# A change to a kernel

A Trainium2 kernel in raw Bass. Each change is traced through the code before it is run; then its result is given, and at the end why.

## The inputs

The reference program's inputs, by name, type and shape:

~~~text
x: float32 [128, 128, 512]
adj: bool [128, 128, 128]
L0_gnn_map_w: float32 [512, 512]
L0_gnn_map_b: float32 [512]
L0_gnn_q_w: float32 [512, 512]
L0_gnn_q_b: float32 [512]
L0_gnn_k_w: float32 [512, 512]
L0_gnn_k_b: float32 [512]
L0_gnn_gcn_map_w: float32 [512, 512]
L0_gnn_gcn_map_b: float32 [512]
L0_gnn_gcn_W: float32 [64, 64]
L1_gnn_Wq: float32 [512, 256]
L1_gnn_Wk: float32 [512, 256]
L1_gnn_Wv: float32 [512, 256]
L1_gnn_Wo: float32 [256, 512]
L1_gnn_bo: float32 [512]
~~~

## The kernel

This version passes the check below. Parts that the changes do not touch are left out, as marked.

~~~python
import math
from contextlib import ExitStack
import concourse.bass as bass
from concourse import mybir
F32 = mybir.dt.float32
U32 = mybir.dt.uint32
BF16 = mybir.dt.bfloat16
F16 = mybir.dt.float16
U8 = mybir.dt.uint8
ALU = mybir.AluOpType
ACT = mybir.ActivationFunctionType
AX_X = mybir.AxisListType.X
AX_XY = mybir.AxisListType.XY
RED = bass.bass_isa.ReduceOp
P = 128
# ... lines 16 to 18 left out
M, M_OUT, V, V_OUT, Q, K, LQ, LK, WO, LV, LV_OUT = range(11)
SCALED = 11
BLOCKED = 1e30
# ... lines 22 to 32 left out
UNITS = (
    (("s1a", -4), ("s1b", -4), ("m01", 2), ("m23", 2), ("wo", -5), ("va", 2), ("lv", -4), ("vb", 3)),
    (("q01", 1), ("o1e", -5), ("q23", 1), ("o1o", -4), ("norm", 1), ("unused", B_MAX), ("k01", 1), ("lq", -3), ("k23", 1), ("nt", 1),
     ("lk", -3), ("wo", -5)),
)
# ... lines 38 to 61 stand in the diff
    units = {}
    def __init__(self, n, i, graphs):
        self.n, self.i, self.graphs = n, i, graphs
        self.late = n >= graphs - LATE
        self.odd = n % 2
    def at(self, f):
        if self.i is None:
            return f(self.n)
        rate = f(self.n + UNROLL) - f(self.n)
        assert f(self.n) > 0 or rate == 0
        return f(self.n) + self.i * rate if rate else f(self.n)
# ... lines 73 to 76 left out
    def unit(self, name, back=0):
        return self.units[self.n - back, name]
FIRST_SLOT = -6
FIRST_MIXED = 0
# ... lines 81 to 84 left out
        return
    engine.wait_ge(sem, count)
def settle(engine, sem, loop):
# ... lines 88 to 97 stand in the diff
    H = D // gcn_W.shape[0]
    DK = D // H
    C = D // P
    INNER = Wq.shape[1]
# ... lines 102 to 107 left out
    Slot.units = place_units(B)
    with ExitStack() as ctx:
        def sb(name, shape, dt=F32):
            return ctx.enter_context(nc.sbuf_tensor(name, shape, dt))
        def sem(name):
            return ctx.enter_context(nc.semaphore(name))
        w_m = [sb(f"w_m_{s}", [P, C, D], F16) for s in ("hi", "lo")]
        w_q = [sb(f"w_q_{s}", [P, C, D], F16) for s in ("hi", "lo")]
        w_k = [sb(f"w_k_{s}", [P, C, D], F16) for s in ("hi", "lo")]
        w_v = [sb(f"w_v_{s}", [P, C, D], F16) for s in ("hi", "lo")]
        w_lq = [sb(f"w_lq_{s}", [P, C, INNER], F16) for s in ("hi", "lo")]
        w_lk = [sb(f"w_lk_{s}", [P, C, INNER], F16) for s in ("hi", "lo")]
# ... lines 120 to 160 left out
        h1_hl = sb("h1_hl", [P, 2, 2, D], F16)
# ... lines 162 to 168 left out
        q_sb, k_sb = qk_sb[:, 0], qk_sb[:, 1]
        q_hl, k_hl = qk_hl[:, 0], qk_hl[:, 1]
# ... lines 171 to 193 left out
        lq_hl = sb("lq_hl", [P, 2, C1, 2 * P], F16)
        lk_hl = sb("lk_hl", [P, 2, C1, 2 * P], F16)
# ... lines 196 to 215 left out
        norm = sb("norm", [P, 2 * H])
# ... lines 217 to 224 left out
        s_ps = ctx.enter_context(nc.psum_tensor("s_ps", [P, 2, 4, P], F32))
        c_ps = ctx.enter_context(nc.psum_tensor("c_ps", [P, 2, 4 * P], F32))
        unit_ps = ctx.enter_context(nc.psum_tensor("unit_ps", [P, BANKS, 4 * P], F32))
# ... lines 228 to 247 left out
        lw_done = sem("lw_done")
        x_in = [sem(f"x_in{i}") for i in range(2)]
        a_in = [sem(f"a_in{i}") for i in range(4)]
        xres_in = [sem(f"xres_in{i}") for i in range(2)]
        h_in = sem("h_in")
        h1_in = sem("h1_in")
        et_in = sem("et_in")
        et_last = sem("et_last")
        p1_in = [sem(f"p1_in{i}") for i in range(2)]
        o1_in = [sem(f"o1_in{i}") for i in range(2)]
        y_out = [sem(f"y_out{i}") for i in range(2)]
        unit_full = sem("unit_full")
        unit_out = [sem(f"unit_out{i}") for i in range(BANKS)]
        s_full = sem("s_full")
# ... lines 262 to 283 left out
        e_hi = sem("e_hi")
        e_lo = sem("e_lo")
# ... lines 286 to 293 left out
        q_hi = sem("q_hi")
        q_lo = sem("q_lo")
        k_hi = sem("k_hi")
# ... lines 297 to 328 left out
        PREP = ([("turn_m", c) for c in range(C)] + [("turn_gcn", 0), ("top_m", 0), ("top_m", 1)]
# ... lines 330 to 335 left out
        def prep_at(kind, part=0):
            full = PREP.index((kind, part)) + 1
# ... lines 338 to 346 left out
        def _(sp):
# ... lines 348 to 369 left out
            def turn_o1(s):
                if s.has(-5):
                    sp.wait_ge(o1_lo, s.at(lambda t: t - 5 + 1))
                    settle(sp, settled_sp, s.i)
                    if s.has(-7):
                        sp.wait_ge(unit_full, s.unit("wo", back=2).full)
# ... lines 376 to 379 left out
            def turn_h1(s):
                if s.has(-2):
                    sp.wait_ge(h1_lo, s.at(lambda t: t - 2 + 1))
                    settle(sp, settled_sp, s.i)
                    back = 3 if s.odd else 2
                    if s.has(-4 - back):
                        sp.wait_ge(unit_full, s.unit("lv", back=back).full)
                    settle(sp, settled_sp, s.i)
                    sp.dma_start_transpose(h1_t[:, (s.n - 2) // 2 % 2, s.n % 2].rearrange("p s c n -> p (s c) n"),
                                           h1_hl[:, s.n % 2].rearrange("p s n -> p (s n)")).then_inc(h1_in, 16)
            def turn_p1(s, behind):
                if s.has(-behind):
                    sp.wait_ge(p1_lo, s.at(lambda t: t - behind + 1))
                    settle(sp, settled_sp, s.i)
                    if s.has(-behind - 2):
                        sp.wait_ge(unit_full, s.unit("o1e" if behind == 4 else "o1o", back=1).full)
# ... lines 396 to 399 left out
            def turn_e(s, part, ready):
                if s.has(0):
                    sp.wait_ge(ready, s.at(lambda t: t + 1))
                    settle(sp, settled_sp, s.i)
                    wait(sp, av_full, s.at(lambda t: t if t != B - 1 else t - 1))
                    settle(sp, settled_sp, s.i)
                    sp.dma_start_transpose(ec_of(s)[:, part], e_hl_of(s)[:, part].rearrange("p h n -> p (h n)")).then_inc(
                        et_last if s.n == B - 1 else et_in, 16)
# ... lines 408 to 414 left out
            def load_residual(s):
                if s.has(0):
                    wait(sp, x1_done, s.at(lambda t: t - 1))
                    settle(sp, settled_sp, s.i)
                    sp.dma_start(xres[:, s.n % 2, :], x[s.graph(0)]).then_inc(xres_in[s.n % 2], 16)
            def store(s):
                if s.has(-5):
                    u = s.unit("wo")
                    sp.wait_ge(unit_out[u.bank], u.before + 1)
                    settle(sp, settled_sp, s.i)
                    sp.dma_start(out[s.graph(-5)], ybuf[:, s.n % 2, :]).then_inc(y_out[s.n % 2], 16)
            def turn_x(s):
                for a in range(2):
                    if s.has(3 + a):
                        sp.wait_ge(h_lo, s.at(lambda t: t + 3 + a + 1))
                        settle(sp, settled_sp, s.i)
                        if s.has(0):
                            sp.wait_ge(unit_full, s.unit("vb", back=3).full)
# ... lines 433 to 442 left out
            def slot(s):
# ... lines 444 to 453 left out
                else:
# ... lines 455 to 460 left out
                    turn_e(s, 1, e_lo)
                    store(s)
                    turn_p1(s, 3)
            load_x(Slot(-5, None, B))
            load_columns(st_map, map_w, map_in)
            load_first_weights()
            first = Slot(-3, None, B)
            turn_x(first)
            load_adj(first)
            load_x(first)
            load_other_weights()
# ... lines 472 to 501 stand in the diff
            store(e)
            turn_o1(g)
            store(f)
            store(g)
            for i in range(2):
                sp.wait_ge(y_out[i], 16 * (B // 2))
        @block.gpsimd
        def _(pool):
# ... lines 510 to 538 left out
            def h1_lower(s):
                if s.has(-2):
                    pool.wait_ge(h1_hi, s.at(lambda t: t - 2 + 1))
                    a = s.n % 2
                    nc.gpsimd.tensor_tensor(h1_hl[:, a, 1, :], h1_sb[:, a, :], h1_hl[:, a, 0, :],
                                            ALU.subtract).then_inc(h1_lo, 1)
            def result_base(s, a=0):
                if s.has(a - 5):
                    wait(pool, y_out[(s.n + a) % 2], s.at(lambda t: 16 * ((t + a - 5) // 2)))
                    nc.gpsimd.tensor_tensor(ybuf[:, (s.n + a) % 2, :], x1[:, (s.n + a - 5) % 8, :], bias_o[:, :],
                                            ALU.add).then_inc(y_base, 1)
            def o1_lower(s, behind):
                if s.has(-behind):
                    pool.wait_ge(o1_hi, s.at(lambda t: t - behind + 1))
                    b = (s.n - behind) % 2
                    nc.gpsimd.tensor_tensor(o_hl[:, b, 1, :], o1_sb[:, b, :], o_hl[:, b, 0, :], ALU.subtract).then_inc(o1_lo, 1)
            def p1_lower(s, behind):
                if s.has(-behind):
                    pool.wait_ge(p1_hi, s.at(lambda t: t - behind + 1))
                    b = (s.n - behind) % 2
                    nc.gpsimd.tensor_tensor(p1_hl[:, b, 1], p1_sb[:, b], p1_hl[:, b, 0], ALU.subtract).then_inc(p1_lo, 1)
            def e_lower(s):
                if s.has(0):
                    pool.wait_ge(e_hi, s.at(lambda t: t + 1))
                    nc.gpsimd.tensor_tensor(e_hl[:, 1], e_sb[:, :, :], e_hl[:, 0], ALU.subtract).then_inc(e_lo, 1)
# ... lines 564 to 576 left out
            def q_lower(s, half):
                if s.has(1):
                    pool.wait_ge(q_hi, s.at(lambda t: t + 1 + half + 1))
# ... lines 580 to 586 stand in the diff
                    wait(pool, x1_done, s.at(lambda t: t - 2))
# ... lines 588 to 593 stand in the diff
                        pool.wait_ge(unit_out[u.bank], u.before + 1)
                    settle(pool, settled_pool, s.i)
                    nc.gpsimd.tensor_scalar(block1[:, s.n % 4, :], adj_in[:, s.n % 4, :], -1.0, BLOCKED, ALU.add,
                                            ALU.mult).then_inc(blocked1, 1)
            def squares_last(s):
                if s.has(1):
                    pool.wait_ge(sq_rest_done, s.at(lambda t: (t + 1) // 2 + 1))
                    nc.gpsimd.tensor_tensor(sq_parts[2], sq_rest[:, :, :], sq_parts[1], ALU.subtract).then_inc(sq_last_done, 1)
            def norm_rows(s):
                if s.has(1):
                    u = s.unit("norm")
                    pool.wait_ge(unit_out[u.bank], u.before + 1)
                    nc.gpsimd.tensor_tensor(norm[:, :], sq_sum[:, :], plus_half[:, :], ALU.pow).then_inc(norm_done, 1)
                    if s.has(-1):
                        pool.wait_ge(unit_full, s.unit("nt", back=2).full)
# ... lines 609 to 621 left out
            def norm_l1(s):
# ... lines 623 to 643 left out
                    pool.wait_ge(ln0_step, before + 3)
                    nc.gpsimd.tensor_tensor(shift0[:, :], nm0[:, :], rstd0[:, :], ALU.mult).then_inc(ln0_step, 1)
            def slot(s):
# ... lines 647 to 653 stand in the diff
                    norm_rows(s)
                    q_lower(s, 1)
                    e_lower(s)
                    result_base(s)
                    norm_l1(s)
                    o1_lower(s, 4)
# ... lines 660 to 666 stand in the diff
                    m_lower(s)
                    p1_lower(s, 3)
                    norm_l1(s)
                    norm_l0(s)
            norm_l0(Slot(-4, None, B))
            x_lower(Slot(-3, None, B))
# ... lines 673 to 675 left out
            early, before_0 = Slot(-2, None, B), Slot(-1, None, B)
            norm_l0(early)
            m_lower(early)
# ... lines 679 to 719 stand in the diff
            def exp_rows(e, neg, heads, done, sums=None):
                for h in range(heads):
                    if sums is None:
# ... lines 723 to 727 left out
            def scores_exp(s):
                if s.has(0):
                    wait(act, den_done, s.at(lambda t: t - 1))
                    act.wait_ge(mx_done, s.at(lambda t: t + 1))
                    nc.scalar.activation(neg_mx[:, :], mx[:, :], ACT.Copy, bias=LOG_EXP_SCALE, scale=-SCALE).then_inc(neg_mx_done, 1)
                    act.wait_ge(neg_mx_done, s.at(lambda t: t + 1))
                    exp_rows(e_of(s), neg_mx[:, :], H, e_done, row_sum[:, s.n % 2, :])
            def l1_exp(s, behind):
# ... lines 736 to 742 left out
                    wait(act, p1_in[b], s.at(lambda t: 16 * ((t - behind) // 2)))
                    nc.scalar.activation(p1_hl[:, b, 0], p1_sb[:, b], ACT.Copy).then_inc(p1_hi, 1)
# ... lines 745 to 751 stand in the diff
                if s.has(ahead):
                    u = s.unit(name)
                    act.wait_ge(unit_out[u.bank], u.before + 1)
                    wait(act, av_full, s.at(lambda t: t + ahead - 3))
                    nc.scalar.activation(v_sb[:, 0, (s.n + ahead) % 4, :, 0:DK],
                                         v_rows_sb[:, s.n % 2 + ahead - 2, :].rearrange("p (h d) -> p h d", h=H),
                                         ACT.Copy).then_inc(v_hi, 1)
            def lv_upper(s):
                if s.has(-4):
                    u = s.unit("lv")
                    act.wait_ge(unit_full, u.full)
                    if s.has(-7):
                        act.wait_ge(unit_full, s.unit("o1o", back=3).full)
# ... lines 765 to 768 left out
            def h1_rows(s):
                if s.has(-1):
                    a = (s.n - 1) % 2
                    act.wait_ge(ln1_step, s.at(lambda t: 4 * t))
                    wait(act, h1_lo, s.at(lambda t: t - 2))
                    nc.scalar.activation(h1_sb[:, a, :], x1[:, (s.n - 1) % 8, :], ACT.Relu, bias=shift1[:, 0:1],
                                         scale=rstd1[:, 0:1]).then_inc(h1_done, 1)
            def h1_upper(s):
                if s.has(-1):
                    a = (s.n - 1) % 2
                    act.wait_ge(h1_done, s.at(lambda t: t))
                    wait(act, h1_in, s.at(lambda t: 16 * (t - 2)))
                    nc.scalar.activation(h1_hl[:, a, 0, :], h1_sb[:, a, :], ACT.Copy).then_inc(h1_hi, 1)
# ... lines 782 to 792 left out
            def o1_upper(s, behind):
                if s.has(-behind):
                    u = s.unit("o1e" if behind == 5 else "o1o")
                    act.wait_ge(unit_out[u.bank], u.before + 1)
                    b = (s.n - behind) % 2
                    wait(act, o1_in[b], s.at(lambda t: 16 * ((t - behind) // 2)))
                    nc.scalar.activation(o_hl[:, b, 0, :], o1_sb[:, b, :], ACT.Copy).then_inc(o1_hi, 1)
            def qk_upper(s, name, src, dst, half, done):
                if s.has(1):
                    u = s.unit(f"{name}{2 * half}{2 * half + 1}")
                    act.wait_ge(unit_out[u.bank], u.before + 1)
                    wait(act, s_full, s.at(lambda t: t + 1))
                    c = slice(2 * half, 2 * half + 2)
                    nc.scalar.activation(dst[:, 0, c, :], src[:, c, :], ACT.Copy).then_inc(done, 1)
            def squares(s):
                if s.has(2):
                    u = s.unit("m23")
                    act.wait_ge(unit_out[u.bank], u.before + 1)
                    if s.has(0):
                        act.wait_ge(unit_full, s.unit("norm", back=1).full)
                    nc.scalar.activation(sq_t[:, :, :], m_sb[:, :, :], ACT.Square).then_inc(squared, 1)
            def m_upper(s):
                if s.has(2):
                    b = (s.n + 2) // 2 % 2
                    u = s.unit("m23")
                    act.wait_ge(unit_out[u.bank], u.before + 1)
                    wait(act, c_full, s.at(lambda t: t))
                    nc.scalar.activation(m_hl[:, b, 0], m_sb[:, :, :], ACT.Copy).then_inc(m_hi, 1)
            def lqk_upper(s, name, dst, k):
                if s.has(-3):
                    u = s.unit(name)
                    act.wait_ge(unit_full, u.full)
                    if s.has(-5):
                        act.wait_ge(unit_full, s.unit("s1b", back=1).full)
                    nc.scalar.activation(dst[:, 0].rearrange("p c n -> p (c n)"), unit_ps[:, u.bank, :], ACT.Copy,
                                         scale=unscale[:, k:k + 1]).then_inc(lqk_hi, 1)
# ... lines 829 to 857 left out
            def split_upper(kind, dst, c, k, scaled):
                ps, _, _, full = prep_at(kind, c)
                act.wait_ge(scale_done, scaled)
                act.wait_ge(prep_full, full)
# ... lines 862 to 868 left out
            early, before_0 = Slot(-2, None, B), Slot(-1, None, B)
# ... lines 870 to 893 left out
            for c in range(3):
                split_upper("turn_k", w_k, c, K, 4)
            qk_upper(before_0, "q", q_sb, q_hl, 0, q_hi)
            split_upper("turn_k", w_k, 3, K, 4)
# ... lines 898 to 901 left out
            qk_upper(before_0, "q", q_sb, q_hl, 1, q_hi)
            v_upper(early, "va", 2)
            v_upper(early, "vb", 3)
            qk_upper(before_0, "k", k_sb, k_hl, 0, k_hi)
# ... lines 906 to 939 stand in the diff
        def _(dve):
            def scores_mask(s):
                if s.has(0):
# ... lines 943 to 953 stand in the diff
            def gate(s):
                if s.has(0):
# ... lines 956 to 961 left out
            def e_lower(s):
                if s.has(0):
                    dve.wait_ge(e_hi, s.at(lambda t: t + 1))
                    nc.vector.tensor_tensor(e_hl_of(s)[:, 1], e_of(s), e_hl_of(s)[:, 0], ALU.subtract).then_inc(e_lo, 1)
            def l1_mask(s, behind):
                if s.has(-behind):
                    b = (s.n - behind) % 2
                    u = s.unit("s1a" if behind == 4 else "s1b")
                    dve.wait_ge(unit_full, s.unit("s1b").full)
# ... lines 971 to 973 left out
                    nc.vector.tensor_tensor(
# ... lines 975 to 977 left out
                        ALU.add).then_inc(unit_out[u.bank], 1)
            def l1_max(s, behind):
                if s.has(-behind):
                    b = (s.n - behind) % 2
                    u = s.unit("s1a" if behind == 4 else "s1b")
                    dve.wait_ge(unit_out[u.bank], u.before + 1)
                    wait(dve, neg_lmx_done, s.at(lambda t: t - behind - 1))
                    nc.vector.tensor_reduce(lmx[:, b, :], p1_sb[:, b], AX_X, ALU.max).then_inc(lmx_done, 1)
            def features(s, name, dst, c0, factor, bias):
                u = s.unit(name)
                dve.wait_ge(unit_full, u.full)
                nc.vector.scalar_tensor_tensor(
                    out=dst[:, c0:c0 + 2, :], in0=unit_ps[:, u.bank, :].rearrange("p (c n) -> p c n", c=2), scalar=factor,
                    in1=bias[:, c0:c0 + 2].unsqueeze(2).broadcast_to([P, 2, 2 * P]), op0=ALU.mult,
                    op1=ALU.add).then_inc(unit_out[u.bank], 1)
# ... lines 993 to 997 left out
            def q_features(s, half):
                if s.has(1):
                    wait(dve, q_lo, s.at(lambda t: t + 1 - 1 + half))
                    features(s, f"q{2 * half}{2 * half + 1}", q_sb, 2 * half, qk_factor[:, 0:1], col_qb)
            def k_features(s, half):
                if s.has(1):
                    features(s, f"k{2 * half}{2 * half + 1}", k_sb, 2 * half, qk_factor[:, 1:2], col_kb)
            def k_lower(s, half):
                if s.has(1):
                    dve.wait_ge(k_hi, s.at(lambda t: t + 1 + half + 1))
                    c = slice(2 * half, 2 * half + 2)
                    nc.vector.tensor_tensor(k_hl[:, 1, c, :], k_sb[:, c, :], k_hl[:, 0, c, :], ALU.subtract).then_inc(k_lo, 1)
            def v_features(s, name, a):
                if s.has(2 + a):
                    u = s.unit(name)
                    dve.wait_ge(unit_full, u.full)
                    wait(dve, v_lo, s.at(lambda t: t + a + 1))
                    nc.vector.scalar_tensor_tensor(out=v_rows_sb[:, a, :], in0=unit_ps[:, u.bank, :], scalar=v_scale[:, 0:1],
                                                   in1=bias_v[:, :], op0=ALU.mult, op1=ALU.add).then_inc(unit_out[u.bank], 1)
            def lv_lower(s):
                if s.has(-4):
# ... lines 1019 to 1021 left out
                    nc.vector.scalar_tensor_tensor(
# ... lines 1023 to 1025 left out
                        op1=ALU.subtract).then_inc(unit_out[u.bank], 1)
            def lqk_lower(s, name, dst, k, n):
                if s.has(-3):
                    u = s.unit(name)
                    dve.wait_ge(lqk_hi, s.at(lambda t: t - 3 + n + 1))
                    nc.vector.scalar_tensor_tensor(
                        out=dst[:, 1].rearrange("p c n -> p (c n)"), in0=unit_ps[:, u.bank, :], scalar=unscale[:, k:k + 1],
                        in1=dst[:, 0].rearrange("p c n -> p (c n)"), op0=ALU.mult,
                        op1=ALU.subtract).then_inc(unit_out[u.bank], 1)
# ... lines 1035 to 1044 left out
            def o1_rows(s, behind):
                if s.has(-behind):
                    u = s.unit("o1e" if behind == 5 else "o1o")
                    dve.wait_ge(unit_full, u.full)
# ... lines 1049 to 1053 left out
                    nc.vector.tensor_tensor(
                        o1_sb[:, (s.n - behind) % 2, :].rearrange("p (h d) -> p h d", h=H1), o1[:, :, 0:DH],
                        inverse.unsqueeze(2).broadcast_to([P, H1, DH]), ALU.mult).then_inc(unit_out[u.bank], 1)
            def norm_sums(s):
                if s.has(1):
                    u = s.unit("norm")
                    dve.wait_ge(unit_full, u.full)
                    wait(dve, norm_done, s.at(lambda t: (t + 1) // 2))
                    nc.vector.tensor_scalar(sq_sum[:, :], unit_ps[:, u.bank, 0:2 * H], least_norm[:, 0:1],
                                            THRESHOLD, ALU.max, ALU.mult).then_inc(unit_out[u.bank], 1)
# ... lines 1064 to 1067 left out
            def threshold_rows(s):
                if s.has(1):
                    u = s.unit("nt")
                    dve.wait_ge(unit_full, u.full)
                    wait(dve, c_full, s.at(lambda t: t + 1))
                    nc.vector.tensor_copy(norm_t[:, :], unit_ps[:, u.bank, 0:P])
                    nc.vector.tensor_tensor(norm_r[:, :, :, :].rearrange("p g c n -> p (g c) n"),
                                            unit_ps[:, u.bank, P:2 * P].unsqueeze(1).broadcast_to([P, 2 * C, P]),
                                            norm_mask[:, :].unsqueeze(2).broadcast_to([P, 2 * C, P]),
                                            ALU.mult).then_inc(unit_out[u.bank], 1)
            def attended(s):
# ... lines 1079 to 1101 left out
            def x1_stats(s):
# ... lines 1103 to 1110 left out
            def result(s):
                if s.has(-5):
                    u = s.unit("wo")
                    dve.wait_ge(unit_full, u.full)
                    dve.wait_ge(y_base, s.at(lambda t: t - 4))
                    nc.vector.scalar_tensor_tensor(out=ybuf[:, s.n % 2, :], in0=unit_ps[:, u.bank, :], scalar=y_scale[:, 0:1],
                                                   in1=ybuf[:, s.n % 2, :], op0=ALU.mult,
                                                   op1=ALU.add).then_inc(unit_out[u.bank], 1)
# ... lines 1119 to 1166 left out
            def peaks(kind, n, k):
                ps, _, _, full = prep_at(kind, 0)
                dve.wait_ge(prep_full, full)
                nc.vector.tensor_reduce(peak[0:n, k:k + 1], ps[0:n, 0:P], AX_X, ALU.max).then_inc(peak_done, 1)
            def tops(kind):
                ps, out, _, full = prep_at(kind, 1)
                dve.wait_ge(prep_full, full)
# ... lines 1174 to 1189 left out
            def root_powers(cols, given, step):
                nc.vector.tensor_scalar(limit[:, cols], given, SQUARE_MIN, None, ALU.max).then_inc(limit_step, 1)
# ... lines 1192 to 1196 left out
            def scale_m():
# ... lines 1198 to 1203 left out
                dve.sem_inc(scale_done, 1)
                dve.sem_inc(out, 1)
# ... lines 1206 to 1213 left out
            def scale_v():
# ... lines 1215 to 1217 left out
                dve.sem_inc(out, 1)
# ... lines 1219 to 1234 left out
                dve.sem_inc(scale_done, 1)
            def scale_q():
                top, out = tops("top_q")
                root_powers(slice(Q, Q + 1), top[:, 0:1], 24)
                scales(slice(Q, Q + 1), 27)
                dve.sem_inc(out, 1)
# ... lines 1241 to 1243 left out
                dve.sem_inc(scale_done, 1)
            def scale_k():
# ... lines 1246 to 1248 left out
                dve.sem_inc(out, 1)
# ... lines 1250 to 1252 left out
                dve.sem_inc(scale_done, 1)
            def tops_l():
# ... lines 1255 to 1257 left out
                dve.sem_inc(out, 1)
            def scale_l():
# ... lines 1260 to 1272 left out
                dve.sem_inc(scale_done, 1)
# ... lines 1274 to 1285 left out
            early, before_0 = Slot(-2, None, B), Slot(-1, None, B)
# ... lines 1287 to 1292 left out
            ps, out, _, full = prep_at("turn_gcn")
            dve.wait_ge(prep_full, full)
            nc.vector.tensor_copy(gcn_bd_t[:, :], ps[:, 0:P]).then_inc(out, 1)
            peaks("top_m", C + 1, 0)
# ... lines 1297 to 1302 left out
            for c in range(C):
                split_lower("turn_m", w_m, c, M, 0)
                if c == 1:
# ... lines 1306 to 1314 stand in the diff
            scale_q()
            split_lower("make_v", w_v, 3, V, C)
            square_rest(early)
            ps, out, _, full = prep_at("bias_v")
            dve.wait_ge(prep_full, full)
# ... lines 1320 to 1322 left out
            peaks("top_k", 1, 3)
            for c in range(3):
                split_lower("turn_q", w_q, c, Q, 2 * C)
# ... lines 1326 to 1331 left out
            q_features(before_0, 0)
            split_lower("turn_k", w_k, 3, K, 3 * C)
            q_features(before_0, 1)
            norm_sums(before_0)
            k_features(before_0, 0)
            peaks("top_l", 4, 4)
            k_lower(before_0, 0)
            tops_l()
            k_features(before_0, 1)
            k_lower(before_0, 1)
            dve.wait_ge(ones_in, ONES)
# ... lines 1343 to 1391 stand in the diff
        def _(pe):
            pe.wait_ge(consts, 7)
            def start_prep(kind, c=0):
# ... lines 1395 to 1407 left out
            def gather_top(kind, first, n):
                nc.tensor.transpose(start_prep(kind, 0)[0:n, 0:P], largest[:, first:first + n], ident[:, :]).then_inc(prep_full, 1)
# ... lines 1410 to 1425 left out
            def start_unit(s, name):
                u = s.unit(name)
                wait(pe, unit_out[u.bank], u.before)
                if u.last and u.last[1] == "s1a":
                    both = s.units[u.last[0], "s1b"]
                    pe.wait_ge(unit_out[both.bank], both.before + 1)
                return unit_ps[:, u.bank]
# ... lines 1433 to 1447 left out
            def row_pairs(outs, mv, st, cols, last=True):
                for c in range(len(outs[0])):
                    for n, (a, b) in enumerate(((0, 0), (0, 1), (1, 0))):
                        for half in range(2):
                            r = slice(half * DK, (half + 1) * DK)
                            ins = nc.tensor.matmul(outs[half][c], st[r, a, c, cols], mv[r, b, c, cols],
                                                   start=n == 0 and (last or c == 0), stop=last and n == 2)
                return ins
            def columns(g):
                return slice(g * P, (g + 1) * P)
            def scores(s):
# ... lines 1459 to 1464 stand in the diff
            def cosines(s):
                if s.has(0):
                    wait(pe, ec_done, s.at(lambda t: t))
                    parts = m_hl[:, s.n // 2 % 2]
                    row_pairs([[c_ps[:, a, c * P:(c + 1) * P] for c in range(C)] for a in range(2)], parts, parts,
                              columns(s.n % 2), last=False)
                    u = s.unit("nt", back=1 + s.n % 2)
                    pe.wait_ge(unit_out[u.bank], u.before + 1)
# ... lines 1473 to 1477 left out
            def l1_scores(s):
                if s.has(-4):
                    u = s.unit("lk", back=1)
                    pe.wait_ge(unit_out[u.bank], u.before + 1)
                    banks = [start_unit(s, "s1a"), start_unit(s, "s1b")]
# ... lines 1483 to 1486 left out
            def weighted_sums(s):
                if s.has(-1):
                    pe.wait_ge(et_last if s.n == B else et_in, 32 if s.n == B else s.at(lambda t: 32 * t))
# ... lines 1490 to 1498 left out
            def norms(s):
# ... lines 1500 to 1509 left out
            def turn_norms(s):
                if s.has(1):
                    pe.wait_ge(norm_split, s.at(lambda t: 2 * ((t + 1) // 2 + 1)))
                    ps = start_unit(s, "nt")
                    nc.tensor.matmul(ps[:, 0:P], norm_parts[:, 0:P], ident16[:, :], start=True, stop=True)
                    nc.tensor.matmul(ps[:, P:2 * P], norm_parts[:, 2 * H:2 * H + P], ident16[:, :], start=True,
                                     stop=True).then_inc(unit_full, 1)
            def l1_sums(s, behind):
                if s.has(-behind):
                    g = s.n - behind
                    pe.wait_ge(p1_in[g % 2], s.at(lambda t: 16 * ((t - behind) // 2 + 1)))
                    if behind == 5:
                        u = s.unit("lv", back=1)
                        pe.wait_ge(unit_out[u.bank], u.before + 1)
# ... lines 1524 to 1530 left out
            def output(s):
                if s.has(-5):
                    b = (s.n - 5) % 2
                    pe.wait_ge(o1_in[b], s.at(lambda t: 16 * ((t - 5) // 2 + 1)))
                    ps = start_unit(s, "wo")
                    rows(ps, w_o, o_t[:, b]).then_inc(unit_full, 1)
# ... lines 1537 to 1540 left out
            def qk_part(s, name, w, half):
# ... lines 1542 to 1555 left out
            def l1_values(s):
                if s.has(-4):
                    ps = start_unit(s, "lv")
                    for a in range(2):
                        ins = rows(ps[:, a * INNER:(a + 1) * INNER], w_lv, h1_t[:, (s.n - 4) // 2 % 2, a])
                    ins.then_inc(unit_full, 1)
            def lqk_part(s, name, w):
                if s.has(-3):
                    pe.wait_ge(h1_in, s.at(lambda t: 16 * (t - 1)))
                    features(s, name, w, 0, h1_t[:, (s.n - 3) // 2 % 2])
            def slot(s):
                if s.n == 3:
                    pe.wait_ge(lw_done, len(st_l))
                scores(s)
                cosines(s)
                if s.odd:
                    qk_part(s, "q", w_q, 0)
                    l1_sums(s, 5)
                    qk_part(s, "q", w_q, 1)
                    weighted_sums(s)
                    l1_sums(s, 4)
                    norms(s)
                    qk_part(s, "k", w_k, 0)
# ... lines 1579 to 1592 left out
            early, before_0 = Slot(-2, None, B), Slot(-1, None, B)
# ... lines 1594 to 1626 left out
            qk_part(before_0, "q", w_q, 0)
            turn("turn_k", st_k, 3)
            qk_part(before_0, "q", w_q, 1)
            norms(before_0)
            evicted("turn_k")
            qk_part(before_0, "k", w_k, 0)
            pe.wait_ge(square_sum, 2 + len(st_l))
            gather_top("top_l", L_FIRST, 4)
            qk_part(before_0, "k", w_k, 1)
            spread_top("top_l", 4, 4)
            pe.wait_ge(ones_in, ONES)
# ... lines 1638 to 1672 stand in the diff
    import numpy as np
    import concourse.bacc as bacc
    from concourse.bass_utils import run_bass_kernel_spmd
# ... lines 1676 to 1688 left out
~~~

## The check

Each version is built for the chip and then run in the instruction-level simulator with its race detector on. The run must end, and the outputs must be finite and agree with the reference within bounds. A version can fail by a data race, a semaphore race, a deadlock, NaN or inf, wrong values, a read of memory that it has not written, or a refusal by the build. The simulator fills memory that was never written with NaN and refuses most reads of bytes that still belong to an earlier tile.

## Change 1, to the kernel above

~~~diff
--- before.py
+++ after.py
@@ -38,24 +38,26 @@
 BANKS = 4
 PREP_BANKS = 4
 LATE = 2
+WRITTEN_OUT = 3
 LATE_UNITS = (
-    (-2, "s1a"), (-2, "s1b"), (-2, "wo"), (-2, "lv"), (-1, "lq"), (-1, "lk"), (0, "lv"), (-1, "o1e"), (0, "s1a"), (0, "s1b"),
-    (-1, "o1o"), (1, "lq"), (1, "lk"), (-1, "wo"), (2, "s1a"), (2, "s1b"), (1, "o1e"), (1, "o1o"), (0, "wo"), (2, "lv"),
-    (1, "wo"), (3, "o1e"), (2, "wo"), (3, "o1o"), (3, "wo"), (4, "wo"),
+    (-3, "q01"), (-3, "o1e"), (-3, "q23"), (-3, "o1o"), (-3, "norm"), (-3, "k01"), (-3, "k23"), (-3, "nt"), (-3, "wo"),
+    (-1, "last_a"), (-1, "last_b"), (-3, "lq"), (-3, "lk"), (-2, "lv"), (-2, "s1a"), (-2, "s1b"), (-2, "wo"), (-1, "lq"), (-1, "lk"),
+    (0, "lv"), (-1, "o1e"), (-1, "o1o"), (0, "s1a"), (0, "s1b"), (1, "lq"), (1, "lk"), (1, "unused"), (-1, "wo"), (2, "s1a"),
+    (2, "s1b"), (2, "lv"), (0, "wo"), (1, "o1e"), (1, "o1o"), (3, "o1e"), (1, "wo"), (3, "o1o"), (2, "wo"), (3, "wo"), (4, "wo"),
 )
 class Unit:
     def __init__(self, bank, before, full, last):
         self.bank, self.before, self.full, self.last = bank, before, full, last
 def place_units(graphs):
-    order = [(u, what, 0 <= u + ahead < graphs) for u in range(FIRST_SLOT, graphs - LATE) for what, ahead in UNITS[u % 2]]
-    order += [(graphs + u, what, True) for u, what in LATE_UNITS]
+    order = [(u, what, 0 <= u + ahead < graphs) for u in range(FIRST_SLOT, graphs - WRITTEN_OUT) for what, ahead in UNITS[u % 2]]
+    order += [(graphs + u, what, what != "unused") for u, what in LATE_UNITS]
     units, used, last, full = {}, [0] * BANKS, [None] * BANKS, 0
     for place, (u, what, there) in enumerate(order):
         bank = place % BANKS
         units[u, what] = Unit(bank, used[bank], full + 1, last[bank])
         if there:
             used[bank] += 1
-            full += 1
+            full += not what.startswith("last")
             last[bank] = (u, what)
     return units
 class Slot:
@@ -88,10 +90,10 @@
     if loop is not None:
         engine.sem_inc(sem, 1)
 def over_slots(engine, graphs, body):
-    for n in range(FIRST_MIXED, graphs - LATE):
+    for n in range(FIRST_MIXED, graphs - WRITTEN_OUT):
         body(Slot(n, None, graphs))
 def late_slots(graphs):
-    return [Slot(n, None, graphs) for n in range(graphs - LATE, graphs + 5)]
+    return [Slot(n, None, graphs) for n in range(graphs - WRITTEN_OUT, graphs + 5)]
 def build(nc, x, adj, map_w, map_b, q_w, q_b, k_w, k_b, gcn_map_w, gcn_map_b, gcn_W, Wq, Wk, Wv, Wo, bo, out):
     B, S, D = x.shape
     assert S == P and B % UNROLL == 0
@@ -472,30 +474,36 @@
             for n in (-2, -1):
                 slot(Slot(n, None, B))
             over_slots(sp, B, slot)
-            a, b, c, d, e, f, g = late_slots(B)
+            z, a, b, c, d, e, f, g = late_slots(B)
+            turn_h1(z)
+            load_residual(z)
+            turn_o1(z)
+            turn_e(z, 0, e_hi)
+            turn_e(z, 1, e_lo)
             turn_o1(a)
             turn_h1(a)
             load_residual(a)
+            store(z)
             turn_e(a, 0, e_hi)
             turn_e(a, 1, e_lo)
-            turn_h1(b)
-            store(a)
             load_residual(b)
             turn_e(b, 0, e_hi)
             turn_e(b, 1, e_lo)
+            turn_h1(b)
+            turn_h1(c)
             turn_p1(a, 4)
+            turn_h1(d)
             turn_p1(a, 3)
-            turn_h1(c)
-            turn_h1(d)
+            store(a)
             turn_o1(b)
+            turn_o1(c)
             turn_p1(c, 4)
             turn_p1(c, 3)
-            turn_o1(c)
             store(b)
             turn_p1(e, 4)
+            turn_p1(e, 3)
+            store(c)
             turn_o1(d)
-            store(c)
-            turn_p1(e, 3)
             turn_o1(e)
             store(d)
             turn_o1(f)
@@ -580,7 +588,7 @@
                     c = slice(2 * half, 2 * half + 2)
                     nc.gpsimd.tensor_tensor(q_hl[:, 1, c, :], q_sb[:, c, :], q_hl[:, 0, c, :],
                                             ALU.subtract).then_inc(q_lo, 1)
-            def keep_and_block(s):
+            def keep_row(s):
                 if s.has(1):
                     r = (s.n + 1) % 4
                     pool.wait_ge(a_in[r], s.at(lambda t: 16 * ((t + 1) // 4 + 1)))
@@ -588,6 +596,7 @@
                     settle(pool, settled_pool, s.i)
                     nc.gpsimd.tensor_scalar(keep[:, r:r + 1], adj_in[:, r, 0:1], v_unkept[:, :], v_unscale[:, 0:1], ALU.mult,
                                             ALU.add).then_inc(kept, 1)
+            def block_mask(s):
                 if s.has(0):
                     if s.has(-4):
                         u = s.unit("s1b", back=1) if s.odd else s.unit("s1a")
@@ -647,7 +656,8 @@
                 if s.odd:
                     h1_lower(s)
                     squares_last(s)
-                    keep_and_block(s)
+                    keep_row(s)
+                    block_mask(s)
                     x_lower(s)
                     o1_lower(s, 5)
                     q_lower(s, 0)
@@ -660,7 +670,8 @@
                 else:
                     h1_lower(s)
                     v_lower(s)
-                    keep_and_block(s)
+                    keep_row(s)
+                    block_mask(s)
                     result_base(s)
                     p1_lower(s, 4)
                     e_lower(s)
@@ -679,41 +690,55 @@
             squares_last(before_0)
             x_lower(before_0)
             pool.wait_ge(scale_done, 2)
-            keep_and_block(before_0)
+            keep_row(before_0)
             q_lower(before_0, 0)
             norm_rows(before_0)
             q_lower(before_0, 1)
             pool.wait_ge(bo_in, 16)
             over_slots(pool, B, slot)
-            a, b, c, d, e, f, g = late_slots(B)
+            z, a, b, c, d, e, f, g = late_slots(B)
+            h1_lower(z)
+            squares_last(z)
+            keep_row(z)
+            block_mask(z)
+            o1_lower(z, 5)
+            q_lower(z, 0)
+            norm_rows(z)
+            q_lower(z, 1)
+            e_lower(z)
+            result_base(z)
+            norm_l1(z)
+            o1_lower(z, 4)
             h1_lower(a)
             v_lower(a)
+            keep_row(a)
+            e_lower(a)
             norm_l1(a)
             h1_lower(b)
-            keep_and_block(a)
             result_base(a)
-            result_base(b)
-            keep_and_block(b)
-            p1_lower(a, 4)
-            p1_lower(a, 3)
             norm_l1(b)
             h1_lower(c)
+            p1_lower(a, 4)
             norm_l1(c)
             h1_lower(d)
+            p1_lower(a, 3)
+            result_base(b)
+            block_mask(a)
+            block_mask(b)
             o1_lower(b, 5)
+            o1_lower(b, 4)
+            p1_lower(c, 4)
+            p1_lower(c, 3)
             result_base(c)
-            p1_lower(c, 4)
-            o1_lower(b, 4)
-            p1_lower(c, 3)
             p1_lower(e, 4)
+            p1_lower(e, 3)
             o1_lower(d, 5)
-            p1_lower(e, 3)
             result_base(d)
             o1_lower(d, 4)
             result_base(e)
             o1_lower(f, 5)
+            o1_lower(f, 4)
             result_base(f)
-            o1_lower(f, 4)
             result_base(g)
         @block.scalar
         def _(act):
@@ -745,7 +770,7 @@
             def e_upper(s):
                 if s.has(0):
                     act.wait_ge(ec_done, s.at(lambda t: t + 1))
-                    if not s.late or s.n == B - 2:
+                    if s.n != B - 1:
                         wait(act, et_in, s.at(lambda t: 32 * t))
                     nc.scalar.activation(e_hl_of(s)[:, 0], e_of(s)[:, :, :], ACT.Copy).then_inc(e_hi, 1)
             def v_upper(s, name, ahead):
@@ -906,34 +931,46 @@
             qk_upper(before_0, "k", k_sb, k_hl, 1, k_hi)
             act.wait_ge(ones_in, ONES)
             over_slots(act, B, slot)
-            a, b, c, d, e, f, g = late_slots(B)
+            z, a, b, c, d, e, f, g = late_slots(B)
+            scores_exp(z)
+            o1_upper(z, 5)
+            qk_upper(z, "q", q_sb, q_hl, 0, q_hi)
+            qk_upper(z, "q", q_sb, q_hl, 1, q_hi)
+            e_upper(z)
+            o1_upper(z, 4)
+            qk_upper(z, "k", k_sb, k_hl, 0, k_hi)
+            qk_upper(z, "k", k_sb, k_hl, 1, k_hi)
+            h1_rows(z)
+            h1_upper(z)
             scores_exp(a)
+            lqk_upper(z, "lq", lq_hl, LQ)
+            e_upper(a)
+            scores_exp(b)
+            lqk_upper(z, "lk", lk_hl, LK)
+            e_upper(b)
             h1_rows(a)
             h1_upper(a)
-            e_upper(a)
             lv_upper(a)
-            scores_exp(b)
-            e_upper(b)
             l1_exp(a, 4)
+            h1_rows(b)
+            h1_upper(b)
             l1_exp(a, 3)
+            h1_rows(c)
+            h1_upper(c)
             lqk_upper(b, "lq", lq_hl, LQ)
             lqk_upper(b, "lk", lk_hl, LK)
-            h1_rows(b)
-            h1_upper(b)
             lv_upper(c)
-            h1_rows(c)
-            h1_upper(c)
             o1_upper(b, 5)
+            o1_upper(b, 4)
             l1_exp(c, 4)
-            o1_upper(b, 4)
             l1_exp(c, 3)
             lqk_upper(d, "lq", lq_hl, LQ)
             lqk_upper(d, "lk", lk_hl, LK)
             l1_exp(e, 4)
+            l1_exp(e, 3)
+            lv_upper(e)
             o1_upper(d, 5)
-            l1_exp(e, 3)
             o1_upper(d, 4)
-            lv_upper(e)
             o1_upper(f, 5)
             o1_upper(f, 4)
         @block.vector
@@ -943,11 +980,19 @@
                     dve.wait_ge(a_in[s.n % 4], s.at(lambda t: 16 * (t // 4 + 1)))
                     dve.wait_ge(s_full, s.at(lambda t: t + 1))
                     wait(dve, e_lo, s.at(lambda t: t if t != B - 1 else t - 1))
+                    if s.n == B - 1:
+                        first, second = s.unit("last_a"), s.unit("last_b")
+                        given = unit_ps[:, first.bank:first.bank + 2, :].rearrange("p a (b n) -> p (a b) n", n=P)
+                    else:
+                        given = s_ps[:, :, :, :].rearrange("p a b n -> p (a b) n")
                     nc.vector.scalar_tensor_tensor(
                         out=e_of(s), in0=adj_in[:, s.n % 4, :].unsqueeze(1).broadcast_to([P, H, P]),
-                        scalar=-BLOCKED, in1=s_ps[:, :, :, :].rearrange("p a b n -> p (a b) n"), op0=ALU.mult,
+                        scalar=-BLOCKED, in1=given, op0=ALU.mult,
                         op1=ALU.add).then_inc(masked, 1)
                     dve.wait_ge(masked, s.at(lambda t: t + 1))
+                    if s.n == B - 1:
+                        dve.sem_inc(unit_out[first.bank], 1)
+                        dve.sem_inc(unit_out[second.bank], 1)
                     if s.late:
                         wait(dve, neg_mx_done, s.at(lambda t: t))
                     nc.vector.tensor_reduce(mx[:, :], e_of(s), AX_X, ALU.max).then_inc(mx_done, 1)
@@ -1306,9 +1351,9 @@
                     peaks("top_v", 3, 1)
             scale_m_out()
             scale_v()
-            peaks("top_q", 1, 2)
             for c in range(3):
                 split_lower("make_v", w_v, c, V, C)
+            peaks("top_q", 1, 2)
             m_features(early, 0)
             x_stats(early)
             m_features(early, 1)
@@ -1343,49 +1388,65 @@
             threshold_rows(before_0)
             dve.wait_ge(ones_in, ONES)
             over_slots(dve, B, slot)
-            a, b, c, d, e, f, g = late_slots(B)
+            z, a, b, c, d, e, f, g = late_slots(B)
+            scores_mask(z)
+            q_features(z, 0)
+            o1_rows(z, 5)
+            q_features(z, 1)
+            gate(z)
+            o1_rows(z, 4)
+            norm_sums(z)
+            attended(z)
+            k_features(z, 0)
+            x1_stats(z)
+            k_lower(z, 0)
+            k_features(z, 1)
+            k_lower(z, 1)
+            threshold_rows(z)
             scores_mask(a)
+            result(z)
+            scores_mask(b)
+            gate(a)
             attended(a)
             x1_stats(a)
-            scores_mask(b)
-            gate(a)
-            l1_mask(a, 4)
-            l1_max(a, 4)
-            e_lower(a)
-            l1_mask(a, 3)
-            l1_max(a, 3)
-            result(a)
-            lv_lower(a)
+            lqk_lower(z, "lq", lq_hl, LQ, 0)
             gate(b)
+            lqk_lower(z, "lk", lk_hl, LK, 1)
             e_lower(b)
             attended(b)
             x1_stats(b)
+            lv_lower(a)
+            l1_mask(a, 4)
+            l1_max(a, 4)
+            l1_mask(a, 3)
             attended(c)
             x1_stats(c)
+            l1_max(a, 3)
+            result(a)
             lqk_lower(b, "lq", lq_hl, LQ, 0)
             lqk_lower(b, "lk", lk_hl, LK, 1)
+            o1_rows(b, 5)
             lv_lower(c)
-            o1_rows(b, 5)
+            o1_rows(b, 4)
             l1_mask(c, 4)
             l1_max(c, 4)
-            o1_rows(b, 4)
             l1_mask(c, 3)
             l1_max(c, 3)
             lqk_lower(d, "lq", lq_hl, LQ, 0)
             lqk_lower(d, "lk", lk_hl, LK, 1)
+            result(b)
             l1_mask(e, 4)
             l1_max(e, 4)
             l1_mask(e, 3)
             l1_max(e, 3)
-            result(b)
+            result(c)
+            lv_lower(e)
             o1_rows(d, 5)
-            result(c)
             o1_rows(d, 4)
-            lv_lower(e)
             result(d)
             o1_rows(f, 5)
+            o1_rows(f, 4)
             result(e)
-            o1_rows(f, 4)
             result(f)
             result(g)
         @block.tensor
@@ -1459,6 +1520,11 @@
                 if s.has(0):
                     pe.wait_ge(k_lo, s.at(lambda t: 2 * (t // 2 + 1)))
                     pe.wait_ge(q_lo, s.at(lambda t: 2 * (t // 2 + 1)))
+                    if s.n == B - 1:
+                        banks = [start_unit(s, "last_a"), start_unit(s, "last_b")]
+                        row_pairs([[banks[a][:, c * P:(c + 1) * P] for c in range(C)] for a in range(2)], k_hl, q_hl,
+                                  columns(s.n % 2)).then_inc(s_full, 1)
+                        return
                     wait(pe, x1_done, s.at(lambda t: t - 1))
                     row_pairs([[s_ps[:, a, c, :] for c in range(C)] for a in range(2)], k_hl, q_hl,
                               columns(s.n % 2)).then_inc(s_full, 1)
@@ -1638,35 +1704,49 @@
             turn_norms(before_0)
             pe.wait_ge(prep_out[0], len(SMALL))
             over_slots(pe, B, slot)
-            a, b, c, d, e, f, g = late_slots(B)
+            z, a, b, c, d, e, f, g = late_slots(B)
+            scores(z)
+            cosines(z)
+            qk_part(z, "q", w_q, 0)
+            l1_sums(z, 5)
+            qk_part(z, "q", w_q, 1)
+            weighted_sums(z)
+            l1_sums(z, 4)
+            norms(z)
+            qk_part(z, "k", w_k, 0)
+            qk_part(z, "k", w_k, 1)
+            turn_norms(z)
+            output(z)
             scores(a)
             cosines(a)
+            scores(b)
+            weighted_sums(a)
+            lqk_part(z, "lq", w_lq)
+            lqk_part(z, "lk", w_lk)
+            cosines(b)
+            l1_values(a)
             l1_scores(a)
-            weighted_sums(a)
+            weighted_sums(b)
             output(a)
-            scores(b)
-            l1_values(a)
-            cosines(b)
-            weighted_sums(b)
+            weighted_sums(c)
             lqk_part(b, "lq", w_lq)
             lqk_part(b, "lk", w_lk)
-            weighted_sums(c)
             l1_values(c)
             l1_sums(b, 5)
+            l1_sums(b, 4)
             l1_scores(c)
-            l1_sums(b, 4)
             lqk_part(d, "lq", w_lq)
             lqk_part(d, "lk", w_lk)
             output(b)
             l1_scores(e)
+            l1_values(e)
+            output(c)
             l1_sums(d, 5)
             l1_sums(d, 4)
-            output(c)
-            l1_values(e)
+            l1_sums(f, 5)
             output(d)
-            l1_sums(f, 5)
+            l1_sums(f, 4)
             output(e)
-            l1_sums(f, 4)
             output(f)
             output(g)
 def kernel(**inputs):
~~~

### Trace

1. Diff hunks, in order.
- Constants and `LATE_UNITS`: `WRITTEN_OUT = 3`; slot B-3 is written out; units `last_a`, `last_b` and `unused` are placed; `full` skips the `last` units.
- `over_slots`/`late_slots`: the late list is z..g = B-3..B+4.
- sp: z's DMAs are added and a..g are reordered.
- pool: `keep_and_block` is split into `keep_row` and `block_mask`; z is added; `e_lower(a)` now runs here.
- act: the `e_upper` condition changes; z is added and the order changes.
- dve: `scores_mask(B-1)` reads unit banks and signals `unit_out`; `peaks("top_q")` moves; `e_lower(a)` is removed; the tail is reordered.
- pe: `scores(B-1)` writes unit banks; z is added; the tail is reordered.

2. Placement. B is even, so slots -6..B-4 hold (B+2)/2 pairs of 20 places plus 8, which is 0 mod 4. The late list therefore starts at bank 0: q01 0, o1e 1, q23 2, o1o 3, norm 0, k01 1, k23 2, nt 3, wo 0, last_a 1, last_b 2, lq 3, lk 0, lv(-2) 1, s1a 2, s1b 3, wo 0, lq(-1) 1, lk 2, lv(0) 3, o1e 0, o1o 1, s1a 2, s1b 3, lq(1) 0, lk 1, unused 2, wo(-1) 3, s1a(2) 0, s1b 1, lv(2) 2, wo(0) 3, o1e(1) 0, o1o 1, o1e(3) 2, wo(1) 3, o1o(3) 0, wo(2) 1, wo(3) 2, wo(4) 3. The slice `first.bank:first.bank + 2` is banks 1:3, which is `last_a` and `last_b`.

3. Does pe issue in that order? q01, o1e, q23, o1o, norm, k01, k23, nt, wo, `scores(b)`, lq, lk, lv, s1a, s1b, wo, lq, lk, lv, o1e, o1o, s1a, s1b, lq, lk, wo(b), s1a, s1b, lv, wo(c), o1e, o1o, o1e(f), wo(d), o1o(f), wo(e), wo(f), wo(g). It is the same list. `scores(b)` increments `s_full`, not `unit_full`, and `full += not what.startswith("last")` allows for that.

4. Does dve free each bank in that order?
- Bank 0: q01, norm, wo(z), lk(z), wo(a), o1e(b), lq(d), s1a(e), o1e(d), o1o(f).
- Bank 1: o1e, k01, last_a, lv(a), lq(b), o1o(b), lk(d), s1b(e), o1o(d), wo(e).
- Bank 2: q23, k23, last_b, s1a(a), lk(b), s1a(c), lv(e), o1e(f), wo(f).
- Bank 3: o1o, nt, lq(z), s1b(a), lv(c), s1b(c), wo(b), wo(c), wo(d), wo(g).
All agree with the placement.

5. May `dve.sem_inc(unit_out[first.bank], 1)` fire while the mask still reads PSUM? The Trainium skill's PSUM page warns that a sequencer increment is no completion signal. Here `dve.wait_ge(masked, ...t + 1)` stands before it, and `masked` is attached to the reading instruction, so the read is complete. The write side is held too: `start_unit` waits for k01 and k23 to be evicted. VectorE takes only one tensor input from PSUM; the other is `adj_in`. Legal.

6. `scores(b)` returns before the `x1_done` wait. That wait protected `s_ps`, which is not written here, while `k_lo` and `q_lo` >= B remain. `scores(a)` still waits `x1_done` >= B-3, which follows `scores_mask(z)`.

7. `turn_h1`: c waits for lv(B-2), whose matmuls read pair (B-6)//2, of the same parity as the destination (B-2)//2. lq(z) and lk(z) read that pair as well, and pe issues them before lv(a). b waits for lv(B-4). The overwrites are closed.

8. Is there a cycle around the tail?
- act `scores_exp(b)` needs `den_done` B-2. If the unseen increment is in `attended(a)`, that needs `weighted_sums(a)`, then `turn_e(z)`, which is issued earlier.
- `h1_upper(c)` needs `h1_in` 16(B-2), from `turn_h1(b)`, which sp issues before `turn_h1(c)`.
- dve `l1_max(a, 3)` stands behind `attended(c)`, which needs `turn_e(b)` and `output(a)`. Neither needs `l1_exp(a, 3)`.
- sp `store(z)` needs `result(z)`, for which `turn_o1(z)` and `result_base(z)` exist.
No cycle appears.

9. `keep_row(a)` covers graph B-1; `keep_row(b)` would have nothing to do. `block_mask(a)` waits for s1a of slot a and `block_mask(b)` for s1b of slot a. Both come before `l1_mask(e, ...)` needs them, and pool work ahead of them does not need graph B-4's scores. Startup drops only a `has(0)` part that is false at slot -1.

10. `e_lo`, who increments? Pool does z (to B-2) and now a (to B-1); dve does b (to B). The earlier tail had a and b both on dve, in order, after `scores_mask(a)` waited `e_lo` >= B-2. Is pool's a-increment ordered before dve's b-increment now?
- dve ahead of `e_lower(b)`: `scores_mask(b)` waits `e_lo` >= t-1 = B-2, which z meets.
- `e_lower(b)` waits only `e_hi` >= B.
- `e_hi` for b comes from act `e_upper(b)`, which waits `ec_done` >= B and skips `et_in` (`if s.n != B - 1`). `e_upper(a)` waits `et_in` 32(B-2), which is z's transposes.
- `cosines(b)` waits `ec_done` >= B-1 and nt; lq(z) and lk(z) wait for h1 of slot z.
- `weighted_sums(b)`, the first to wait for a's transposes, is issued after `cosines(b)`. dve `attended(b)` stands after `e_lower(b)`.

11. Does another path lead from pool after `e_lower(a)` to dve? `norm_l1(a)` feeds `h1_rows(a)`, which act issues after `e_upper(b)`. `h1_lower(b)` and `result_base(a)` come later still. Unseen lines of `gate` and `x1_stats` could hold a wait, but no printed line gives one.

12. Consequence. sp `turn_e(a, 1, e_lo)` waits `e_lo` >= B-1. With the count at B-2, either pool's increment for a or dve's for b can meet it. If dve's arrives first, the transpose reads `e_hl[:, 1]` while pool is still writing it. Timing favours pool, since b's chain is long, but semaphores alone order engines. The same holds for a detector that compares increments.

13. Moving `peaks("top_q")` after three `split_lower("make_v", ...)` calls touches `peak_done` order. `prep_at` counts and the split's waits are partly unseen; the printed lines show no cycle.

14. Weighing. Banks, counts and queues agree. The fault met first is the unordered pair of `e_lo` increments on pool and dve, a semaphore race; a data race on `e_hl` would follow from it. The forecast is a semaphore-race failure, with the reservation that an unseen wait in `gate` may order the pair.

Verdict before the run: it fails with a semaphore race (chance of passing: 30 in 100).

### Result

The version failed with a semaphore race.

~~~text
SemaphoreRace: DVE (I-24278) increments semaphore 176:e_lo from 127 to 128 and is not ordered after SP (I-3438)'s wait for it >= 127, which can be met by Pool (I-8398) (incremented it to 127) and also by this update: on hardware the wait may pass after either.
~~~

## Trying a fix

Steps 10 to 12 found this: DVE's 127 to 128 is `e_lower(b)`, Pool's 127 is `e_lower(a)`, SP's wait is `turn_e(a, 1, e_lo)`. A repair can order DVE's increment after Pool's; a wait in DVE's `e_lower` does that and leaves `e_lower(a)` on Pool.

~~~diff
--- before.py
+++ after.py
@@ -1008,4 +1008,5 @@
                 if s.has(0):
                     dve.wait_ge(e_hi, s.at(lambda t: t + 1))
+                    dve.wait_ge(e_lo, s.at(lambda t: t))
                     nc.vector.tensor_tensor(e_hl_of(s)[:, 1], e_of(s), e_hl_of(s)[:, 0], ALU.subtract).then_inc(e_lo, 1)
             def l1_mask(s, behind):
~~~

At slot B-1 the wait asks for 127, which only Pool's increment can supply, so DVE's increment follows every increment that SP's wait counts. The new risk is a cycle, but `e_upper(a)` precedes `e_upper(b)`, which DVE already awaits, and Pool's printed work before `e_lower(a)` needs nothing behind `e_lower(b)`. A second fault in the reordered tail, hidden by this one, is the larger risk. Chance of passing: 77 in 100.

The patched version failed with a semaphore race.

~~~text
SemaphoreRace: SP (I-3453) increments semaphore 138:h1_in from 2016 to 2032 and is not ordered after PE (I-57871)'s wait for it >= 2016, which can be met by SP (I-3450) (incremented it to 2016) and also by this update: on hardware the wait may pass after either.
~~~

### A second try, on top of the first

The `e_lo` race no longer shows, and another that it hid now does. With B = 128, 2016 is 16 * (B - 2). SP's increment to 2016 is `turn_h1(b)`, that to 2032 is `turn_h1(c)`, and PE's wait is in `lqk_part(b)`. Before change 1, ACT ran `lqk_upper(b)` before `h1_upper(b)`, so the `h1_lo` that `turn_h1(c)` awaits followed PE's wait. The change moved `h1_upper(b)` ahead and set `turn_h1(c)` directly behind `turn_h1(b)`. ACT's wait in `h1_upper(b)` is only for 16 * (B - 3). A repair must order each late transpose after the previous one's completion. A wait in `turn_h1` keeps the new order, and also protects ACT's waits for 2000 and 2016 in `h1_upper(b)` and `h1_upper(c)`.

~~~diff
--- before.py
+++ after.py
@@ -388,4 +388,6 @@
                         sp.wait_ge(unit_full, s.unit("lv", back=back).full)
                     settle(sp, settled_sp, s.i)
+                    if s.late:
+                        wait(sp, h1_in, s.at(lambda t: 16 * (t - 2)))
                     sp.dma_start_transpose(h1_t[:, (s.n - 2) // 2 % 2, s.n % 2].rearrange("p s c n -> p (s c) n"),
                                            h1_hl[:, s.n % 2].rearrange("p s n -> p (s n)")).then_inc(h1_in, 16)
~~~

For slots a to d the wait counts exactly the `h1_in` increments of the transposes already issued, so it cannot close a cycle. `turn_h1(c)` then increments only after the count has reached 2016 through `turn_h1(b)`, which makes PE's wait safe. `o1_in` and `p1_in` alternate by graph parity, and their upper copies wait for the previous transpose, so they look ordered. A further fault in the reordered tail, perhaps in a left-out line, remains the risk. Chance of passing: 77 in 100.

The patched version passed the check.

The first run bears out the wait on `e_lo`, and the second bears out the wait on `h1_in` as a cure; nothing was run on a chip. "must order each late transpose after the previous one's completion" goes beyond the message, which names only `turn_h1(c)`, and beyond the rule, since an order after PE's wait would also be safe. At `d` the wait is more than the printed waits ask for: `turn_h1(d)` already follows `h1_upper(c)`, which waits for 2016, and the printed wait above that, in `lqk_part(d)`, counts every transpose. The waits at `a`, `b` and `d` were never tested alone. The patch gives up overlap between late transposes, and SP's later work queues behind them. A separate semaphore for the last two, with the wait in `lqk_part(d)` adapted, would also keep `turn_h1(c)` from filling PE's count.

## Why change 1 failed

An increment that a wait did not count is safe if it is ordered after that wait, or after the increments that the wait counted. Before the change, DVE did the last two subtractions on one in-order queue, and `scores_mask(a)` waited for Pool's last increment. The change gave the first of the two to Pool, and nothing ordered DVE's increment after Pool's or after SP's wait.

A chip could be harmed. The Trainium skill's architecture overview says engines run in parallel and are ordered only by semaphores, so if DVE came first SP would transpose a low half of E that Pool had not finished writing. The long chain before DVE's update makes that unlikely; not run.

For `h1_in` the same rule covers increments that all come from SP. By the Trainium skill's DMA page, a transfer's engines finish independently, and two transfers in flight on one semaphore can fill a count before the earlier one has landed. Issue order on SP is therefore not enough: while both increment `h1_in`, an order of `turn_h1(c)` after PE's wait or after the completion of `turn_h1(b)` makes PE's wait for 2016 safe.

The trace in hindsight. The forecast was right. Step 10 decided it by asking "`e_lo`, who increments?", and step 12 named the very SP wait and pair. The result settles the doubt of steps 11 and 14 about unseen waits in `gate` or `x1_stats`: none orders the pair. Steps 8 and 13 rested partly on left-out lines.

Step 8 is incomplete: "`h1_upper(c)` needs `h1_in` 16(B-2), from `turn_h1(b)`". It asked only whether the count can be reached, and not whether `turn_h1(c)`, which adds to the same semaphore, can help to fill it. The trace missed this second race. The run after the first try reported it at PE's wait for the same count.

To carry over. When one of several steps that increment a shared semaphore moves to another engine, check at each handover that the next engine's increment is ordered after the previous engine's last one, or after every wait that counts that one but not the next. When a producer is hoisted above a consumer, check that its DMA cannot fill an earlier DMA's count.
